# First version of a fused DLRM tower: embedding gather, three-layer cross network and top MLP, hand-synchronised over five engines with a per-batch-tile loop

A Trainium2 kernel in raw Bass, reviewed for correctness before it was run.

## The reference

~~~python
import numpy as np
import jax
import jax.numpy as jnp
def _softmax(x, axis=-1):
    return jax.nn.softmax(x, axis=axis)
def _gelu(x):
    return jax.nn.gelu(x, approximate=True)
def _silu(x):
    return jax.nn.silu(x)
def _sigmoid(x):
    return jax.nn.sigmoid(x)
def _layernorm(x, axis=-1, eps=1e-05):
    m = jnp.mean(x, axis=axis, keepdims=True)
    v = jnp.var(x, axis=axis, keepdims=True)
    return (x - m) / jnp.sqrt(v + eps)
def _scatter_add(tgt, idx, src, axis=0):
    return tgt.at[idx].add(src)
def _segment_sum(src, seg, n):
    return jax.ops.segment_sum(src, seg, n)
kernel_name = 'mk_dlrm_tower_d1_rec_r8_1ddd2b'
def setup_inputs(seed: int=0):
    np.random.seed(seed)
    _w = jnp.asarray
    def _rec_inputs():
        import jax
        import jax.numpy as jnp
        _tk = jax.random.key(seed)
        dense_ctx = jax.random.normal(jax.random.fold_in(_tk, 190), (512, 16), jnp.float32)
        ids = jnp.stack([jax.random.randint(jax.random.fold_in(_tk, 200 + f), (512,), 0, v, jnp.int32) for f, v in enumerate([1000, 1250, 1250, 12500, 125000, 12500, 1250, 125000, 1250, 12500, 1000, 12500, 1250, 12500, 1250, 12500, 125000, 12500, 125000, 12500, 125000, 1000, 12500, 12500, 1250, 1000, 125000, 1250, 125000, 12500, 1000, 1250, 1000, 1250, 125000, 1000, 1000, 1250, 1250])], axis=1)
        tbl_0 = 0.05 * jax.random.normal(jax.random.fold_in(_tk, 500 + 0), (1000, 16), jnp.float32)
        tbl_1 = 0.05 * jax.random.normal(jax.random.fold_in(_tk, 500 + 1), (1250, 16), jnp.float32)
        tbl_2 = 0.05 * jax.random.normal(jax.random.fold_in(_tk, 500 + 2), (1250, 16), jnp.float32)
        tbl_3 = 0.05 * jax.random.normal(jax.random.fold_in(_tk, 500 + 3), (12500, 16), jnp.float32)
        tbl_4 = 0.05 * jax.random.normal(jax.random.fold_in(_tk, 500 + 4), (125000, 16), jnp.float32)
        tbl_5 = 0.05 * jax.random.normal(jax.random.fold_in(_tk, 500 + 5), (12500, 16), jnp.float32)
        tbl_6 = 0.05 * jax.random.normal(jax.random.fold_in(_tk, 500 + 6), (1250, 16), jnp.float32)
        tbl_7 = 0.05 * jax.random.normal(jax.random.fold_in(_tk, 500 + 7), (125000, 16), jnp.float32)
        tbl_8 = 0.05 * jax.random.normal(jax.random.fold_in(_tk, 500 + 8), (1250, 16), jnp.float32)
        tbl_9 = 0.05 * jax.random.normal(jax.random.fold_in(_tk, 500 + 9), (12500, 16), jnp.float32)
        tbl_10 = 0.05 * jax.random.normal(jax.random.fold_in(_tk, 500 + 10), (1000, 16), jnp.float32)
        tbl_11 = 0.05 * jax.random.normal(jax.random.fold_in(_tk, 500 + 11), (12500, 16), jnp.float32)
        tbl_12 = 0.05 * jax.random.normal(jax.random.fold_in(_tk, 500 + 12), (1250, 16), jnp.float32)
        tbl_13 = 0.05 * jax.random.normal(jax.random.fold_in(_tk, 500 + 13), (12500, 16), jnp.float32)
        tbl_14 = 0.05 * jax.random.normal(jax.random.fold_in(_tk, 500 + 14), (1250, 16), jnp.float32)
        tbl_15 = 0.05 * jax.random.normal(jax.random.fold_in(_tk, 500 + 15), (12500, 16), jnp.float32)
        tbl_16 = 0.05 * jax.random.normal(jax.random.fold_in(_tk, 500 + 16), (125000, 16), jnp.float32)
        tbl_17 = 0.05 * jax.random.normal(jax.random.fold_in(_tk, 500 + 17), (12500, 16), jnp.float32)
        tbl_18 = 0.05 * jax.random.normal(jax.random.fold_in(_tk, 500 + 18), (125000, 16), jnp.float32)
        tbl_19 = 0.05 * jax.random.normal(jax.random.fold_in(_tk, 500 + 19), (12500, 16), jnp.float32)
        tbl_20 = 0.05 * jax.random.normal(jax.random.fold_in(_tk, 500 + 20), (125000, 16), jnp.float32)
        tbl_21 = 0.05 * jax.random.normal(jax.random.fold_in(_tk, 500 + 21), (1000, 16), jnp.float32)
        tbl_22 = 0.05 * jax.random.normal(jax.random.fold_in(_tk, 500 + 22), (12500, 16), jnp.float32)
        tbl_23 = 0.05 * jax.random.normal(jax.random.fold_in(_tk, 500 + 23), (12500, 16), jnp.float32)
        tbl_24 = 0.05 * jax.random.normal(jax.random.fold_in(_tk, 500 + 24), (1250, 16), jnp.float32)
        tbl_25 = 0.05 * jax.random.normal(jax.random.fold_in(_tk, 500 + 25), (1000, 16), jnp.float32)
        tbl_26 = 0.05 * jax.random.normal(jax.random.fold_in(_tk, 500 + 26), (125000, 16), jnp.float32)
        tbl_27 = 0.05 * jax.random.normal(jax.random.fold_in(_tk, 500 + 27), (1250, 16), jnp.float32)
        tbl_28 = 0.05 * jax.random.normal(jax.random.fold_in(_tk, 500 + 28), (125000, 16), jnp.float32)
        tbl_29 = 0.05 * jax.random.normal(jax.random.fold_in(_tk, 500 + 29), (12500, 16), jnp.float32)
        tbl_30 = 0.05 * jax.random.normal(jax.random.fold_in(_tk, 500 + 30), (1000, 16), jnp.float32)
        tbl_31 = 0.05 * jax.random.normal(jax.random.fold_in(_tk, 500 + 31), (1250, 16), jnp.float32)
        tbl_32 = 0.05 * jax.random.normal(jax.random.fold_in(_tk, 500 + 32), (1000, 16), jnp.float32)
        tbl_33 = 0.05 * jax.random.normal(jax.random.fold_in(_tk, 500 + 33), (1250, 16), jnp.float32)
        tbl_34 = 0.05 * jax.random.normal(jax.random.fold_in(_tk, 500 + 34), (125000, 16), jnp.float32)
        tbl_35 = 0.05 * jax.random.normal(jax.random.fold_in(_tk, 500 + 35), (1000, 16), jnp.float32)
        tbl_36 = 0.05 * jax.random.normal(jax.random.fold_in(_tk, 500 + 36), (1000, 16), jnp.float32)
        tbl_37 = 0.05 * jax.random.normal(jax.random.fold_in(_tk, 500 + 37), (1250, 16), jnp.float32)
        tbl_38 = 0.05 * jax.random.normal(jax.random.fold_in(_tk, 500 + 38), (1250, 16), jnp.float32)
        _rk = jax.random.fold_in(_tk, 7)
        W_top1 = 0.05 * jax.random.normal(jax.random.fold_in(_tk, 801), (400, 512), jnp.float32)
        W_top2 = 0.0441942 * jax.random.normal(jax.random.fold_in(_tk, 802), (512, 256), jnp.float32)
        W_top3 = 0.0625 * jax.random.normal(jax.random.fold_in(_tk, 803), (256, 1), jnp.float32)
        b_top1 = jnp.zeros((512,), jnp.float32)
        b_top2 = jnp.zeros((256,), jnp.float32)
        return (dense_ctx, ids, tbl_0, tbl_1, tbl_2, tbl_3, tbl_4, tbl_5, tbl_6, tbl_7, tbl_8, tbl_9, tbl_10, tbl_11, tbl_12, tbl_13, tbl_14, tbl_15, tbl_16, tbl_17, tbl_18, tbl_19, tbl_20, tbl_21, tbl_22, tbl_23, tbl_24, tbl_25, tbl_26, tbl_27, tbl_28, tbl_29, tbl_30, tbl_31, tbl_32, tbl_33, tbl_34, tbl_35, tbl_36, tbl_37, tbl_38, W_top1, b_top1, W_top2, b_top2, W_top3)
    dense_ctx, ids, tbl_0, tbl_1, tbl_2, tbl_3, tbl_4, tbl_5, tbl_6, tbl_7, tbl_8, tbl_9, tbl_10, tbl_11, tbl_12, tbl_13, tbl_14, tbl_15, tbl_16, tbl_17, tbl_18, tbl_19, tbl_20, tbl_21, tbl_22, tbl_23, tbl_24, tbl_25, tbl_26, tbl_27, tbl_28, tbl_29, tbl_30, tbl_31, tbl_32, tbl_33, tbl_34, tbl_35, tbl_36, tbl_37, tbl_38, W_top1, b_top1, W_top2, b_top2, W_top3 = _rec_inputs()
    def _L0_rec_setup():
        import jax, jax.numpy as jnp
        import numpy as np
        B, F0, D = (256, 39, 16)
        CROSS = [128, 128, 128]
        key = jax.random.key(seed)
        k0, k1, k2, k3 = jax.random.split(key, 4)
        inputs = jax.random.normal(k0, (B, F0, D), dtype=jnp.float32)
        f0 = jax.random.normal(k1, (F0 * F0, CROSS[0]), dtype=jnp.float32) * 0.05
        f1 = jax.random.normal(k2, (CROSS[0] * F0, CROSS[1]), dtype=jnp.float32) * 0.05
        f2 = jax.random.normal(k3, (CROSS[1] * F0, CROSS[2]), dtype=jnp.float32) * 0.05
        return {'inputs': inputs, 'f0': f0, 'f1': f1, 'f2': f2}
    _L0_rec_all = _L0_rec_setup()
    _L0_rec_in = {k: v for k, v in _L0_rec_all.items() if k in ('f0', 'f1', 'f2')}
    del _L0_rec_all
    return {'dense_ctx': dense_ctx, 'ids': ids, 'tbl_0': tbl_0, 'tbl_1': tbl_1, 'tbl_2': tbl_2, 'tbl_3': tbl_3, 'tbl_4': tbl_4, 'tbl_5': tbl_5, 'tbl_6': tbl_6, 'tbl_7': tbl_7, 'tbl_8': tbl_8, 'tbl_9': tbl_9, 'tbl_10': tbl_10, 'tbl_11': tbl_11, 'tbl_12': tbl_12, 'tbl_13': tbl_13, 'tbl_14': tbl_14, 'tbl_15': tbl_15, 'tbl_16': tbl_16, 'tbl_17': tbl_17, 'tbl_18': tbl_18, 'tbl_19': tbl_19, 'tbl_20': tbl_20, 'tbl_21': tbl_21, 'tbl_22': tbl_22, 'tbl_23': tbl_23, 'tbl_24': tbl_24, 'tbl_25': tbl_25, 'tbl_26': tbl_26, 'tbl_27': tbl_27, 'tbl_28': tbl_28, 'tbl_29': tbl_29, 'tbl_30': tbl_30, 'tbl_31': tbl_31, 'tbl_32': tbl_32, 'tbl_33': tbl_33, 'tbl_34': tbl_34, 'tbl_35': tbl_35, 'tbl_36': tbl_36, 'tbl_37': tbl_37, 'tbl_38': tbl_38, 'W_top1': W_top1, 'b_top1': b_top1, 'W_top2': W_top2, 'b_top2': b_top2, 'W_top3': W_top3, 'L0_rec_f0': _L0_rec_in['f0'], 'L0_rec_f1': _L0_rec_in['f1'], 'L0_rec_f2': _L0_rec_in['f2']}
def reference(dense_ctx, ids, tbl_0, tbl_1, tbl_2, tbl_3, tbl_4, tbl_5, tbl_6, tbl_7, tbl_8, tbl_9, tbl_10, tbl_11, tbl_12, tbl_13, tbl_14, tbl_15, tbl_16, tbl_17, tbl_18, tbl_19, tbl_20, tbl_21, tbl_22, tbl_23, tbl_24, tbl_25, tbl_26, tbl_27, tbl_28, tbl_29, tbl_30, tbl_31, tbl_32, tbl_33, tbl_34, tbl_35, tbl_36, tbl_37, tbl_38, W_top1, b_top1, W_top2, b_top2, W_top3, L0_rec_f0, L0_rec_f1, L0_rec_f2):
    import jax
    import jax.numpy as jnp
    def _L0_rec_ref(inputs, f0, f1, f2):
        import jax, jax.numpy as jnp
        import numpy as np
        B, F0, D = (256, 39, 16)
        CROSS = [128, 128, 128]
        filters = [f0, f1, f2]
        x0 = inputs
        xk = inputs
        outs = []
        for W in filters:
            b, f, d = x0.shape
            g = xk.shape[1]
            z = jnp.einsum('bfd,bgd->bfgd', x0, xk).reshape(b, f * g, d)
            cur = jnp.einsum('bpd,pm->bmd', z, W)
            outs.append(cur)
            xk = cur
        result = jnp.concatenate(outs, axis=1)
        return jnp.sum(result, axis=-1)
    e = jnp.stack([tbl_0[ids[:, 0]], tbl_1[ids[:, 1]], tbl_2[ids[:, 2]], tbl_3[ids[:, 3]], tbl_4[ids[:, 4]], tbl_5[ids[:, 5]], tbl_6[ids[:, 6]], tbl_7[ids[:, 7]], tbl_8[ids[:, 8]], tbl_9[ids[:, 9]], tbl_10[ids[:, 10]], tbl_11[ids[:, 11]], tbl_12[ids[:, 12]], tbl_13[ids[:, 13]], tbl_14[ids[:, 14]], tbl_15[ids[:, 15]], tbl_16[ids[:, 16]], tbl_17[ids[:, 17]], tbl_18[ids[:, 18]], tbl_19[ids[:, 19]], tbl_20[ids[:, 20]], tbl_21[ids[:, 21]], tbl_22[ids[:, 22]], tbl_23[ids[:, 23]], tbl_24[ids[:, 24]], tbl_25[ids[:, 25]], tbl_26[ids[:, 26]], tbl_27[ids[:, 27]], tbl_28[ids[:, 28]], tbl_29[ids[:, 29]], tbl_30[ids[:, 30]], tbl_31[ids[:, 31]], tbl_32[ids[:, 32]], tbl_33[ids[:, 33]], tbl_34[ids[:, 34]], tbl_35[ids[:, 35]], tbl_36[ids[:, 36]], tbl_37[ids[:, 37]], tbl_38[ids[:, 38]]], axis=1)
    z = _L0_rec_ref(e, L0_rec_f0, L0_rec_f1, L0_rec_f2)
    z = z.reshape(z.shape[0], -1)
    h = jnp.concatenate([z, dense_ctx], axis=1)
    h = jnp.maximum(h @ W_top1 + b_top1, 0.0)
    h = jnp.maximum(h @ W_top2 + b_top2, 0.0)
    y = h @ W_top3
    return y
_drawn_inputs = setup_inputs
def setup_inputs(seed=0):
    import zlib
    import numpy as np
    out = dict(_drawn_inputs(seed))
    spreads = {'b_top1': (0.0, 0.6), 'b_top2': (0.0, 0.1)}
    factors = {'tbl_0': 4.593,
     'tbl_1': 5.155,
     'tbl_2': 5.023,
     'tbl_3': 4.905,
     'tbl_4': 4.878,
     'tbl_5': 5.109,
     'tbl_6': 4.906,
     'tbl_7': 4.78,
     'tbl_8': 4.949,
     'tbl_9': 4.424,
     'tbl_10': 4.877,
     'tbl_11': 4.765,
     'tbl_12': 4.492,
     'tbl_13': 4.493,
     'tbl_14': 4.725,
     'tbl_15': 4.924,
     'tbl_16': 5.169,
     'tbl_17': 4.747,
     'tbl_18': 4.815,
     'tbl_19': 5.303,
     'tbl_20': 5.017,
     'tbl_21': 4.696,
     'tbl_22': 4.456,
     'tbl_23': 4.802,
     'tbl_24': 4.504,
     'tbl_25': 4.468,
     'tbl_26': 5.062,
     'tbl_27': 4.918,
     'tbl_28': 4.463,
     'tbl_29': 4.828,
     'tbl_30': 5.002,
     'tbl_31': 4.539,
     'tbl_32': 4.792,
     'tbl_33': 4.65,
     'tbl_34': 4.544,
     'tbl_35': 4.587,
     'tbl_36': 4.71,
     'tbl_37': 4.894,
     'tbl_38': 5.054,
     'L0_rec_f1': 4.938,
     'L0_rec_f2': 8.0}
    for name, (base, spread) in spreads.items():
        noise = np.random.default_rng([zlib.crc32(name.encode()), seed]).standard_normal(out[name].shape)
        drawn = base * np.exp(spread * noise) if base else spread * noise
        out[name] = jnp.asarray(drawn.astype(out[name].dtype))
    for name, factor in factors.items():
        out[name] = (out[name] * factor).astype(out[name].dtype)
    return out
~~~

## The kernel

A first version; none has passed the check yet.

The kernel gathers 39 embeddings per row and splits them into three exact bf16 parts. It runs a software pipeline over sixteen 32-row chunks in which each compute engine walks the same twenty positions per chunk, with lookahead. Layer 0 uses cyclic shifts so that each unordered pair is computed once. Layer 1 uses float32r hi/lo products, and layer 2 sums over the embedding axis first through a masked product. The MLP runs once per 128 rows at the end of every fourth slot.

~~~python
import concourse.bass as bass
from concourse import mybir
from contextlib import ExitStack
F0, D, MAPS = 39, 16, 128
B, CB, SB = 512, 32, 8
CHUNKS = B // CB
COLS = CB * D
SUBS = CB // SB
BT, PER_BT = 128, 128 // CB
PARTS = 3
XR = PARTS * F0
SHIFTS = (F0 + 1) // 2
T0 = (SHIFTS + 2) // 3
T0_ROWS = [min(3, SHIFTS - 3 * t) * F0 for t in range(T0)]
FG = (F0 + 3) // 4
FG_ROWS = [32 * min(4, F0 - 4 * i) for i in range(FG)]
GG = MAPS // 32
HALVES = 2 * FG
RING = 4
H1, H2 = 512, 256
SEL_A = 0
SEL_B = SEL_A + 3 * F0
SEL_F = SEL_B + T0 * 3 * F0
SEL_3 = SEL_F + FG * 128
IDB = SEL_3 + F0 + 1
SEL_COLS = IDB + 128
def dlrm_tower(nc, dense_t, ids, tables, w0a, w0b, w1, w2, wt1, wt1d, wt2, wt3, bt1, bt2, sel, eye_mask, y):
    fp32, bf16, f32r, i32 = mybir.dt.float32, mybir.dt.bfloat16, mybir.dt.float32r, mybir.dt.int32
    ALU, ACT, AX = mybir.AluOpType, mybir.ActivationFunctionType, mybir.AxisListType
    with ExitStack() as ctx:
        def sb(name, shape, dt=fp32):
            return ctx.enter_context(nc.sbuf_tensor(name, shape, dt))
        def bank(name):
            return ctx.enter_context(nc.psum_tensor(name, [128, 512], fp32))
        def sem(name):
            return ctx.enter_context(nc.semaphore(name))
        sel_sb = sb("sel_sb", [128, SEL_COLS], bf16)
        sel_a = sel_sb[0:XR, SEL_A:SEL_A + 3 * F0]
        eye_sb = sb("eye_sb", [128, 128 + SB])
        eye = eye_sb[:, 0:128]
        mask = eye_sb[:, 128:128 + SB]
        w0_sb = sb("w0_sb", [3 * F0, T0, MAPS])
        w1_hi = sb("w1_hi", [128, FG * GG, MAPS], f32r)
        w1_lo = sb("w1_lo", [128, FG * GG, MAPS], f32r)
        w2_sb = sb("w2_sb", [128, F0, MAPS])
        wt1_sb = sb("wt1_sb", [128, 3, H1])
        wt1d_sb = sb("wt1d_sb", [D, H1])
        wt2_sb = sb("wt2_sb", [128, H1 // 128, H2])
        wt3_sb = sb("wt3_sb", [128, H2 // 128])
        bt1_sb = sb("bt1_sb", [128, H1 // 128])
        bt2_sb = sb("bt2_sb", [128, H2 // 128])
        dense_sb = sb("dense_sb", [D, B])
        ids_sb = sb("ids_sb", [128, B // BT, F0], i32)
        ids_now = sb("ids_now", [128, F0], i32)
        e_sb = sb("e_sb", [128, F0, D])
        e_rest = sb("e_rest", [128, D, F0])
        e_parts = sb("e_parts", [128, D, PARTS, F0], bf16)
        x0t = sb("x0t", [XR, 4, COLS], bf16)
        a_sb = sb("a_sb", [3 * F0, COLS])
        z0_sb = sb("z0_sb", [3 * F0, COLS])
        x1_sb = sb("x1_sb", [128, 2, COLS])
        x1_rep = sb("x1_rep", [128, 2, GG, COLS])
        z_sb = sb("z_sb", [128, RING, 2, COLS])
        z_hi = sb("z_hi", [128, RING, 2, COLS], f32r)
        z_lo = sb("z_lo", [128, RING, 2, COLS], f32r)
        x2_sb = sb("x2_sb", [128, COLS])
        x2t_sb = sb("x2t_sb", [128, 2, 128 + F0])
        diag_sb = sb("diag_sb", [128, 2, SB, F0])
        s_sb = sb("s_sb", [128, FG * GG, BT])
        out0 = sb("out0", [128, BT])
        out1 = sb("out1", [128, BT])
        out2 = sb("out2", [128, BT])
        h1_sb = sb("h1_sb", [128, H1 // 128, BT])
        h2_sb = sb("h2_sb", [128, H2 // 128, BT])
        y_sb = sb("y_sb", [1, BT])
        w0_raw = z_sb[0:3 * F0, :, :, :].rearrange("p r j c -> p (r j c)")
        w0a_raw = w0_raw[:, 0:T0 * MAPS].rearrange("p (t m) -> p t m", t=T0)
        w0b_raw = w0_raw[:, T0 * MAPS:2 * T0 * MAPS].rearrange("p (t m) -> p t m", t=T0)
        rep_ps = [bank("rep_ps0"), bank("rep_ps1")]
        pair_ps = bank("pair_ps")
        x1_ps = bank("x1_ps")
        x2_ps = [bank("x2_ps0"), bank("x2_ps1")]
        turn_ps = bank("turn_ps")
        s_ps = bank("s_ps")
        consts_in = sem("consts_in")
        ids_in = sem("ids_in")
        w0_in = sem("w0_in")
        w1_in = sem("w1_in")
        late_in = sem("late_in")
        ids_moved = sem("ids_moved")
        e_in = sem("e_in")
        e_split = sem("e_split")
        e_step = sem("e_step")
        w0_ready = sem("w0_ready")
        w1_hi_ready = sem("w1_hi_ready")
        w1_lo_ready = sem("w1_lo_ready")
        turned = sem("turned")
        x0t_ready = sem("x0t_ready")
        a_done = sem("a_done")
        a_ready = sem("a_ready")
        pair_done = sem("pair_done")
        z0_ready = sem("z0_ready")
        x1_done = sem("x1_done")
        x1_ready = sem("x1_ready")
        x1_spread = [sem("x1_spread0"), sem("x1_spread1")]
        rep_done = sem("rep_done")
        z_ready = sem("z_ready")
        z_hi_ready = sem("z_hi_ready")
        z_lo_pool = sem("z_lo_pool")
        z_lo_dve = sem("z_lo_dve")
        l1_done = sem("l1_done")
        x2_ready = sem("x2_ready")
        sum0_done = sem("sum0_done")
        sum1_done = sem("sum1_done")
        x2t_done = sem("x2t_done")
        x2t_ready = sem("x2t_ready")
        diag_ready = sem("diag_ready")
        s_done = sem("s_done")
        s_ready = sem("s_ready")
        out2_done = sem("out2_done")
        out2_ready = sem("out2_ready")
        h1_done = sem("h1_done")
        h1_ready = sem("h1_ready")
        h2_done = sem("h2_done")
        h2_ready = sem("h2_ready")
        y_done = sem("y_done")
        y_ready = sem("y_ready")
        y_stored = sem("y_stored")
        LATE = 8
        SPREADS = 16 * GG * 4
        def exists(t, k):
            return not isinstance(t, int) or 0 <= 4 * t + k < CHUNKS
        def slots(eng, one):
            for k in (-2, -1, 0):
                one(0, k)
            with eng.Fori(0, B // BT - 1) as t:
                for k in range(1, PER_BT + 1):
                    one(t, k)
            for k in range(1, PER_BT + 1):
                one(B // BT - 1, k)
        block = ctx.enter_context(nc.Block())
        @block.sync
        def _(sp):
            sp.dma_start(sel_sb[:, :], sel).then_inc(consts_in, 16)
            sp.dma_start(eye_sb[:, :], eye_mask).then_inc(consts_in, 16)
            sp.dma_start(w0a_raw, w0a).then_inc(w0_in, 16)
            sp.dma_start(w0b_raw, w0b).then_inc(w0_in, 16)
            sp.dma_start(s_sb[:, :, :], w1).then_inc(w1_in, 16)
            sp.dma_start(w2_sb[:, :, :], w2).then_inc(late_in, 16)
            sp.dma_start(wt1_sb[:, :, :], wt1).then_inc(late_in, 16)
            sp.dma_start(wt1d_sb[:, :], wt1d).then_inc(late_in, 16)
            sp.dma_start(wt2_sb[:, :, :], wt2).then_inc(late_in, 16)
            sp.dma_start(wt3_sb[:, :], wt3).then_inc(late_in, 16)
            sp.dma_start(bt1_sb[:, :], bt1).then_inc(late_in, 16)
            sp.dma_start(bt2_sb[:, :], bt2).then_inc(late_in, 16)
            sp.dma_start(dense_sb[:, :], dense_t).then_inc(late_in, 16)
            def value(x):
                return x if isinstance(x, int) else sp.snap(x)
            def slot(t, k):
                n = k + 1
                if exists(t, n):
                    x1_count, z_count = value(4 * t + n + 1), value(HALVES * 4 * t + HALVES * (n - 1))
                    sp.wait_ge(x1_ready, x1_count)
                    if not isinstance(t, int) or 4 * t + n >= 2:
                        sp.wait_ge(z_ready, z_count)
                    for j in range(GG):
                        for r in range(4):
                            sp.dma_start(x1_rep[32 * r:32 * r + 32, n % 2, j, :],
                                         x1_sb[32 * j:32 * j + 32, n % 2, :]).then_inc(x1_spread[n % 2], 16)
                if k == PER_BT:
                    row, y_count, stored_count = value(t * BT), value(t + 1), value(16 * t + 16)
                    sp.wait_ge(y_ready, y_count)
                    sp.dma_start(y[:, bass.ds(row, BT)], y_sb[:, :]).then_inc(y_stored, 16)
                    sp.wait_ge(y_stored, stored_count)
            slots(sp, slot)
        @block.gpsimd
        def _(pool):
            pool.dma_start(ids_sb[:, :, :], ids).then_inc(ids_in, 16)
            pool.wait_ge(ids_in, 16)
            def gather(t, part):
                if part == 0:
                    if not isinstance(t, int) or t > 0:
                        pool.wait_ge(e_in, 16 * F0 * t)
                        pool.wait_ge(e_split, t)
                    nc.gpsimd.tensor_copy(ids_now[:, :], ids_sb[:, bass.ds(t, 1), :].rearrange("p a f -> p (a f)"))\
                        .then_inc(ids_moved, 1)
                    return
                for f in range(3 * part - 3, min(3 * part, F0)):
                    pool.indirect_dma_start(
                        out=e_sb[:, f, :], out_offset=None, in_=tables[f],
                        in_offset=bass.IndirectOffsetOnAxis(ap=ids_now[:, f:f + 1], axis=0)).then_inc(e_in, 16)
            gather(0, 0)
            pool.wait_ge(ids_moved, 1)
            for part in range(1, HALVES):
                gather(0, part)
            def slot(t, k):
                for h in range(HALVES):
                    if k == 1 and h == 1 and exists(t, PER_BT):
                        pool.wait_ge(ids_moved, t + 2)
                    if exists(t, k + (h + 1) // HALVES):
                        n = HALVES * k + h + 1
                        pool.wait_ge(z_hi_ready, HALVES * 4 * t + n + 1)
                        if not isinstance(t, int) or HALVES * 4 * t + n >= RING:
                            pool.wait_ge(l1_done, HALVES * 4 * t + n + 1 - RING)
                        js = 2 - n % 2
                        nc.gpsimd.tensor_tensor(z_lo[:, n % RING, 0:js, :], z_sb[:, n % RING, 0:js, :],
                                                z_hi[:, n % RING, 0:js, :].bitcast(fp32),
                                                ALU.subtract).then_inc(z_lo_pool, 1)
                    if h % 3 == 1 and 4 <= h < 4 + 3 * SUBS and exists(t, k - 1):
                        s = (h - 4) // 3
                        pool.wait_ge(x2t_ready, SUBS * 4 * t + SUBS * (k - 1) + s + 1)
                        nc.gpsimd.tensor_tensor(
                            diag_sb[:, s % 2, :, :],
                            x2t_sb[:, s % 2, 128:128 + F0].rearrange("p (a f) -> p a f", a=1).broadcast_to([128, SB, F0]),
                            mask.rearrange("p (b a) -> p b a", a=1).broadcast_to([128, SB, F0]),
                            ALU.mult).then_inc(diag_ready, 1)
                    if k == 1 and exists(t, PER_BT):
                        gather(t + 1, h)
            slots(pool, slot)
        @block.scalar
        def _(act):
            act.wait_ge(w1_in, 16)
            nc.scalar.activation(w1_hi[:, :, :], s_sb[:, :, :], ACT.Copy).then_inc(w1_hi_ready, 1)
            def slot(t, k):
                for h in range(HALVES):
                    if exists(t, k + (h + 2) // HALVES):
                        n = HALVES * k + h + 2
                        act.wait_ge(z_ready, HALVES * 4 * t + n + 1)
                        if not isinstance(t, int) or HALVES * 4 * t + n >= RING:
                            act.wait_ge(l1_done, HALVES * 4 * t + n + 1 - RING)
                        nc.scalar.activation(z_hi[:, n % RING, :, :], z_sb[:, n % RING, :, :],
                                             ACT.Copy).then_inc(z_hi_ready, 1)
                    if h == 0 and exists(t, k - 1):
                        act.wait_ge(l1_done, HALVES * 4 * t + HALVES * k)
                        nc.scalar.activation(x2_sb[:, :], x2_ps[(k - 1) % 2][:, :], ACT.Copy).then_inc(x2_ready, 1)
                    if h % 3 == 0 and 3 <= h < 3 + 3 * SUBS and exists(t, k - 1):
                        s = (h - 3) // 3
                        act.wait_ge(x2t_done, SUBS * 4 * t + SUBS * (k - 1) + s + 1)
                        nc.scalar.activation(x2t_sb[:, s % 2, :], turn_ps[:, 0:128 + F0], ACT.Copy)\
                            .then_inc(x2t_ready, 1)
                    if h % 3 == 0 and 6 <= h < 6 + 3 * SUBS and exists(t, k - 1):
                        s = (h - 6) // 3
                        act.wait_ge(s_done, SUBS * 4 * t + SUBS * (k - 1) + s + 1)
                        at = (k - 1) % PER_BT * CB + s * SB
                        nc.scalar.activation(s_sb[:, 0:F0, at:at + SB].rearrange("p f b -> p b f"),
                                             s_ps[:, 0:SB * F0].rearrange("p (b f) -> p b f", b=SB),
                                             ACT.Copy).then_inc(s_ready, 1)
                    if h == 14 and exists(t, k + 1):
                        act.wait_ge(x1_done, 4 * t + k + 2)
                        if not isinstance(t, int) or 4 * t + k + 1 >= 2:
                            act.wait_ge(x1_spread[(k + 1) % 2], SPREADS * (2 * t) + SPREADS * ((k + 1) // 2))
                            act.wait_ge(sum0_done, 4 * t + k)
                        nc.scalar.activation(x1_sb[:, (k + 1) % 2, :], x1_ps[:, :], ACT.Copy).then_inc(x1_ready, 1)
                    if h == 16 and exists(t, k + 2):
                        act.wait_ge(turned, 4 * t + k + 3)
                        nc.scalar.activation(
                            x0t[:, (k + 2) % 4, :].rearrange("p (s d b) -> p d s b", s=SUBS, d=D),
                            turn_ps[0:XR, :].rearrange("p (d s b) -> p d s b", d=D, s=SUBS),
                            ACT.Copy).then_inc(x0t_ready, 1)
                    if h == 19 and exists(t, k + 2):
                        act.wait_ge(a_done, 4 * t + k + 3)
                        nc.scalar.activation(a_sb[:, :], pair_ps[0:3 * F0, :], ACT.Copy).then_inc(a_ready, 1)
                    if k == PER_BT and h == 17:
                        act.wait_ge(out2_done, t + 1)
                        nc.scalar.activation(out2[:, :], s_ps[:, 0:BT], ACT.Copy).then_inc(out2_ready, 1)
                if k == PER_BT:
                    act.wait_ge(late_in, 16 * LATE)
                    act.wait_ge(h1_done, t + 1)
                    for m in range(H1 // 128):
                        last = nc.scalar.activation(h1_sb[:, m, :], turn_ps[:, m * BT:(m + 1) * BT], ACT.Relu,
                                                    bias=bt1_sb[:, m:m + 1])
                    last.then_inc(h1_ready, 1)
                    act.wait_ge(h2_done, t + 1)
                    for m in range(H2 // 128):
                        last = nc.scalar.activation(h2_sb[:, m, :], s_ps[:, m * BT:(m + 1) * BT], ACT.Relu,
                                                    bias=bt2_sb[:, m:m + 1])
                    last.then_inc(h2_ready, 1)
                    act.wait_ge(y_done, t + 1)
                    nc.scalar.activation(y_sb[:, :], turn_ps[0:1, 0:BT], ACT.Copy).then_inc(y_ready, 1)
            slots(act, slot)
        @block.vector
        def _(dve):
            dve.wait_ge(w0_in, 32)
            nc.vector.tensor_tensor(w0_sb[:, :, :], w0a_raw, w0b_raw, ALU.add).then_inc(w0_ready, 1)
            dve.wait_ge(w1_hi_ready, 1)
            nc.vector.tensor_tensor(w1_lo[:, :, :], s_sb[:, :, :], w1_hi[:, :, :].bitcast(fp32),
                                    ALU.subtract).then_inc(w1_lo_ready, 1)
            e_df = e_sb[:, :, :].rearrange("p f d -> p d f")
            def split(t, step):
                if step == 0:
                    dve.wait_ge(e_in, 16 * F0 * t + 16 * F0)
                    if not isinstance(t, int) or t > 0:
                        dve.wait_ge(turned, 4 * t)
                    nc.vector.tensor_copy(e_parts[:, :, 0, :], e_df).then_inc(e_step, 1)
                    dve.wait_ge(e_step, 3 * t + 1)
                if step == 1:
                    nc.vector.tensor_tensor(e_rest[:, :, :], e_df, e_parts[:, :, 0, :], ALU.subtract).then_inc(e_step, 1)
                    dve.wait_ge(e_step, 3 * t + 2)
                if step == 2:
                    nc.vector.tensor_copy(e_parts[:, :, 1, :], e_rest[:, :, :]).then_inc(e_step, 1)
                    dve.wait_ge(e_step, 3 * t + 3)
                if step == 3:
                    nc.vector.tensor_tensor(e_parts[:, :, 2, :], e_rest[:, :, :], e_parts[:, :, 1, :],
                                            ALU.subtract).then_inc(e_split, 1)
            for step in range(4):
                split(0, step)
            def slot(t, k):
                for h in range(HALVES):
                    if exists(t, k + (h + 2) // HALVES):
                        n = HALVES * k + h + 2
                        i, jp = n % HALVES // 2, n % 2
                        dve.wait_ge(rep_done, FG * 4 * t + n // 2 + 1)
                        if h == HALVES - 2:
                            at = k + 1
                            dve.wait_ge(x1_spread[at % 2], SPREADS * (2 * t) + SPREADS * (at // 2 + 1))
                        if not isinstance(t, int) or HALVES * 4 * t + n >= RING:
                            dve.wait_ge(z_hi_ready, HALVES * 4 * t + n + 1 - RING)
                            dve.wait_ge(z_lo_pool, HALVES * 4 * t + n + 1 - RING)
                        nc.vector.tensor_tensor(
                            z_sb[:, n % RING, :, :],
                            rep_ps[n // 2 % 2][:, :].rearrange("p (a c) -> p a c", a=1).broadcast_to([128, 2, COLS]),
                            x1_rep[:, (k + (h + 2) // HALVES) % 2, 2 * jp:2 * jp + 2, :],
                            ALU.mult).then_inc(z_ready, 1)
                    if h % 2 == 0 and h < 2 * T0 and exists(t, k + 1):
                        i = h // 2
                        rows = T0_ROWS[i]
                        dve.wait_ge(pair_done, T0 * 4 * t + T0 * (k + 1) + i + 1)
                        nc.vector.tensor_tensor(z0_sb[0:rows, :], pair_ps[0:rows, :], a_sb[0:rows, :],
                                                ALU.mult).then_inc(z0_ready, 1)
                    if h % 2 == 1 and exists(t, k):
                        n = HALVES * k + h
                        dve.wait_ge(z_hi_ready, HALVES * 4 * t + n + 1)
                        if not isinstance(t, int) or HALVES * 4 * t + n >= RING:
                            dve.wait_ge(l1_done, HALVES * 4 * t + n + 1 - RING)
                        nc.vector.tensor_tensor(z_lo[:, n % RING, 1, :], z_sb[:, n % RING, 1, :],
                                                z_hi[:, n % RING, 1, :].bitcast(fp32),
                                                ALU.subtract).then_inc(z_lo_dve, 1)
                    if h == 3 and exists(t, k - 1):
                        at = (k - 1) % PER_BT * CB
                        dve.wait_ge(x1_ready, 4 * t + k)
                        nc.vector.tensor_reduce(
                            out0[:, at:at + CB].rearrange("p (s b) -> p s b", s=SUBS),
                            x1_sb[:, (k - 1) % 2, :].rearrange("p (s d b) -> p s b d", s=SUBS, d=D),
                            axis=AX.X, op=ALU.add).then_inc(sum0_done, 1)
                    if h == 7 and exists(t, k - 1):
                        at = (k - 1) % PER_BT * CB
                        dve.wait_ge(x2_ready, 4 * t + k)
                        nc.vector.tensor_reduce(
                            out1[:, at:at + CB].rearrange("p (s b) -> p s b", s=SUBS),
                            x2_sb[:, :].rearrange("p (s d b) -> p s b d", s=SUBS, d=D),
                            axis=AX.X, op=ALU.add).then_inc(sum1_done, 1)
                    if k == 2 and exists(t, PER_BT) and h in (5, 7, 9, 11):
                        split(t + 1, (h - 5) // 2)
            slots(dve, slot)
        @block.tensor
        def _(pe):
            pe.wait_ge(consts_in, 32)
            def slot(t, k):
                for h in range(HALVES):
                    i = h // 2
                    if h % 2 == 0 and exists(t, k + (i + 2) // FG):
                        g = FG * k + i + 2
                        at = (k + (i + 2) // FG) % 4
                        f = (i + 2) % FG
                        if g % FG == 0:
                            pe.wait_ge(x0t_ready, 4 * t + k + 2)
                        if not isinstance(t, int) or FG * 4 * t + g >= 2:
                            pe.wait_ge(z_ready, HALVES * 4 * t + 2 * (g - 1))
                        nc.tensor.matmul(rep_ps[g % 2][:, :], sel_sb[0:XR, SEL_F + 128 * f:SEL_F + 128 * (f + 1)],
                                         x0t[:, at, :], start=True, stop=True).then_inc(rep_done, 1)
                    if h % 2 == 0 and 1 <= i <= T0 and exists(t, k + 1):
                        rows = T0_ROWS[i - 1]
                        pe.wait_ge(z0_ready, T0 * 4 * t + T0 * (k + 1) + i)
                        if i == 1:
                            pe.wait_ge(w0_ready, 1)
                            if not isinstance(t, int) or 4 * t + k + 1 > 0:
                                pe.wait_ge(x1_ready, 4 * t + k + 1)
                        mm = nc.tensor.matmul(x1_ps[:, :], w0_sb[0:rows, i - 1, :], z0_sb[0:rows, :],
                                              start=(i == 1), stop=(i == T0))
                        if i == T0:
                            mm.then_inc(x1_done, 1)
                    if h % 2 == 0 and i < T0 and exists(t, k + 1):
                        rows = T0_ROWS[i]
                        if i == 0:
                            pe.wait_ge(a_ready, 4 * t + k + 2)
                        nc.tensor.matmul(pair_ps[0:rows, :],
                                         sel_sb[0:XR, SEL_B + 3 * F0 * i:SEL_B + 3 * F0 * i + rows],
                                         x0t[:, (k + 1) % 4, :], start=True, stop=True).then_inc(pair_done, 1)
                    if h % 3 == 2 and 2 <= h < 2 + 3 * SUBS and exists(t, k - 1):
                        s = (h - 2) // 3
                        if s == 0:
                            pe.wait_ge(x2_ready, 4 * t + k)
                            if exists(t, k + 1):
                                pe.wait_ge(x0t_ready, 4 * t + k + 2)
                        else:
                            pe.wait_ge(x2t_ready, SUBS * 4 * t + SUBS * (k - 1) + s)
                        nc.tensor.transpose(turn_ps[:, 0:128], x2_sb[:, 128 * s:128 * s + 128], eye)
                        nc.tensor.matmul(turn_ps[:, 128:128 + F0], x0t[:, (k - 1) % 4, 128 * s:128 * s + 128],
                                         sel_sb[0:XR, SEL_3:SEL_3 + F0], start=True, stop=True).then_inc(x2t_done, 1)
                    if h % 3 == 2 and 5 <= h < 5 + 3 * SUBS and exists(t, k - 1):
                        s = (h - 5) // 3
                        pe.wait_ge(diag_ready, SUBS * 4 * t + SUBS * (k - 1) + s + 1)
                        if s > 0:
                            pe.wait_ge(s_ready, SUBS * 4 * t + SUBS * (k - 1) + s)
                        nc.tensor.matmul(s_ps[:, 0:SB * F0], x2t_sb[:, s % 2, 0:128],
                                         diag_sb[:, s % 2, :, :].rearrange("p b f -> p (b f)"),
                                         start=True, stop=True).then_inc(s_done, 1)
                    if h == 15 and exists(t, k + 2):
                        q = (k + 2) % 4
                        if q == 0:
                            pe.wait_ge(e_split, t + (k + 2) // 4 + 1)
                        if exists(t, k - 1):
                            pe.wait_ge(x2t_ready, SUBS * 4 * t + SUBS * k)
                        for d in range(D):
                            mm = nc.tensor.matmul(turn_ps[0:XR, CB * d:CB * (d + 1)],
                                                  e_parts[CB * q:CB * (q + 1), d, :, :].rearrange("p a f -> p (a f)"),
                                                  sel_sb[CB * q:CB * (q + 1), IDB + CB * q:IDB + CB * (q + 1)],
                                                  start=True, stop=True)
                        mm.then_inc(turned, 1)
                    if h == 18 and exists(t, k + 2):
                        pe.wait_ge(x0t_ready, 4 * t + k + 3)
                        nc.tensor.matmul(pair_ps[0:3 * F0, :], sel_a, x0t[:, (k + 2) % 4, :],
                                         start=True, stop=True).then_inc(a_done, 1)
                    if k == PER_BT and h in (16, 17):
                        if h == 16:
                            pe.wait_ge(late_in, 16 * LATE)
                            pe.wait_ge(s_ready, SUBS * 4 * t + SUBS * PER_BT)
                        for f in (range(0, F0 // 2) if h == 16 else range(F0 // 2, F0)):
                            mm = nc.tensor.matmul(s_ps[:, 0:BT], w2_sb[:, f, :], s_sb[:, f, :],
                                                  start=(f == 0), stop=(f == F0 - 1))
                        if h == 17:
                            mm.then_inc(out2_done, 1)
                    if exists(t, k):
                        n = HALVES * k + h
                        if n == 0 and isinstance(t, int) and t == 0:
                            pe.wait_ge(w1_lo_ready, 1)
                        pe.wait_ge(z_lo_pool, HALVES * 4 * t + n + 1)
                        if h % 2 == 1:
                            pe.wait_ge(z_lo_dve, FG * 4 * t + (n + 1) // 2)
                        rows = FG_ROWS[i]
                        for jj in range(2):
                            w = GG * i + 2 * (h % 2) + jj
                            acc = x2_ps[k % 2][:, :]
                            hi, lo = z_hi[0:rows, n % RING, jj, :], z_lo[0:rows, n % RING, jj, :]
                            nc.tensor.matmul(acc, w1_hi[0:rows, w, :], hi, start=(w == 0), stop=False)
                            nc.tensor.matmul(acc, w1_hi[0:rows, w, :], lo, start=False, stop=False)
                            mm = nc.tensor.matmul(acc, w1_lo[0:rows, w, :], hi, start=False,
                                                  stop=(w == FG * GG - 1))
                        mm.then_inc(l1_done, 1)
                if k == PER_BT:
                    pe.wait_ge(out2_ready, t + 1)
                    pe.wait_ge(sum1_done, 4 * t + 4)
                    for m in range(H1 // 128):
                        cols = slice(m * 128, (m + 1) * 128)
                        to = turn_ps[:, m * BT:(m + 1) * BT]
                        nc.tensor.matmul(to, wt1_sb[:, 0, cols], out0[:, :], start=True, stop=False)
                        nc.tensor.matmul(to, wt1_sb[:, 1, cols], out1[:, :], start=False, stop=False)
                        nc.tensor.matmul(to, wt1_sb[:, 2, cols], out2[:, :], start=False, stop=False)
                        mm = nc.tensor.matmul(to, wt1d_sb[:, cols], dense_sb[:, bass.ds(t * BT, BT)],
                                              start=False, stop=True)
                    mm.then_inc(h1_done, 1)
                    pe.wait_ge(h1_ready, t + 1)
                    for m in range(H2 // 128):
                        for q in range(H1 // 128):
                            mm = nc.tensor.matmul(s_ps[:, m * BT:(m + 1) * BT], wt2_sb[:, q, m * 128:(m + 1) * 128],
                                                  h1_sb[:, q, :], start=(q == 0), stop=(q == H1 // 128 - 1))
                    mm.then_inc(h2_done, 1)
                    pe.wait_ge(h2_ready, t + 1)
                    for q in range(H2 // 128):
                        mm = nc.tensor.matmul(turn_ps[0:1, 0:BT], wt3_sb[:, q:q + 1], h2_sb[:, q, :],
                                              start=(q == 0), stop=(q == H2 // 128 - 1))
                    mm.then_inc(y_done, 1)
            slots(pe, slot)
def constants():
    import numpy as np
    import ml_dtypes
    sel = np.zeros((128, SEL_COLS), ml_dtypes.bfloat16)
    f = np.arange(F0)
    for part in range(PARTS):
        rows = part * F0 + f
        for s in range(3):
            sel[rows, SEL_A + s * F0 + f] = 1
        for s in range(SHIFTS):
            sel[part * F0 + (f + s) % F0, SEL_B + s * F0 + f] = 1
        for field in range(F0):
            sel[part * F0 + field, SEL_F + 32 * field:SEL_F + 32 * (field + 1)] = 1
        sel[rows, SEL_3 + f] = 1
    sel[np.arange(128), IDB + np.arange(128)] = 1
    eye_mask = np.zeros((128, 128 + SB), np.float32)
    eye_mask[np.arange(128), np.arange(128)] = 1
    eye_mask[np.arange(128), 128 + np.arange(128) % SB] = 1
    return sel, eye_mask
def kernel(dense_ctx, ids, W_top1, b_top1, W_top2, b_top2, W_top3, L0_rec_f0, L0_rec_f1, L0_rec_f2, **tables):
    import numpy as np
    import concourse.bacc as bacc
    from concourse.bass_utils import run_bass_kernel_spmd
    sel, eye_mask = constants()
    f = np.arange(F0)
    def pair_rows(w, mirrored):
        out = np.zeros((3 * F0, T0, MAPS), np.float32)
        for s in range(1 if mirrored else 0, SHIFTS):
            g = (f + s) % F0
            out[s % 3 * F0 + f, s // 3] = w[g * F0 + f if mirrored else f * F0 + g]
        return out
    f0, f1, f2 = (np.asarray(a) for a in (L0_rec_f0, L0_rec_f1, L0_rec_f2))
    padded = np.zeros((4 * FG, MAPS, MAPS), np.float32)
    padded[0:F0] = f1.reshape(F0, MAPS, MAPS)
    arrays = {
        "dense_t": np.asarray(dense_ctx).T,
        "ids_in": np.asarray(ids).reshape(B // BT, BT, F0).transpose(1, 0, 2),
        "w0a": pair_rows(f0, False),
        "w0b": pair_rows(f0, True),
        "w1": padded.reshape(FG, 4, GG, 32, MAPS).transpose(1, 3, 0, 2, 4).reshape(128, FG * GG, MAPS),
        "w2": f2.reshape(F0, MAPS, MAPS).transpose(1, 0, 2),
        "wt1": np.asarray(W_top1)[0:3 * MAPS].reshape(3, MAPS, H1).transpose(1, 0, 2),
        "wt1d": np.asarray(W_top1)[3 * MAPS:],
        "wt2": np.asarray(W_top2).reshape(H1 // 128, 128, H2).transpose(1, 0, 2),
        "wt3": np.asarray(W_top3).reshape(H2 // 128, 128).T,
        "bt1": np.asarray(b_top1).reshape(H1 // 128, 128).T,
        "bt2": np.asarray(b_top2).reshape(H2 // 128, 128).T,
        "sel": sel,
        "eye_mask": eye_mask,
    }
    for i in range(F0):
        arrays[f"tbl_{i}"] = np.asarray(tables[f"tbl_{i}"])
    arrays = {"in_" + n: np.ascontiguousarray(a) for n, a in arrays.items()}
    nc = bacc.Bacc("TRN2", target_bir_lowering=False, num_devices=1)
    a = {n: nc.dram_tensor(n, x.shape, mybir.dt.from_np(x.dtype), kind="ExternalInput").ap() for n, x in arrays.items()}
    y = nc.dram_tensor("out_y", (1, B), mybir.dt.float32, kind="ExternalOutput").ap()
    dlrm_tower(nc, a["in_dense_t"], a["in_ids_in"], [a[f"in_tbl_{i}"] for i in range(F0)], a["in_w0a"], a["in_w0b"],
               a["in_w1"], a["in_w2"], a["in_wt1"], a["in_wt1d"], a["in_wt2"], a["in_wt3"], a["in_bt1"], a["in_bt2"],
               a["in_sel"], a["in_eye_mask"], y)
    r = run_bass_kernel_spmd(nc, [arrays], core_ids=[0])
    return r.results[0]["out_y"].reshape(B, 1)
~~~

## The check

The check is the build for the chip, then a run in the instruction-level simulator with its race detector on. The run must end, and the outputs must be finite and agree with the reference within bounds. The ways it can end:

A. it passes
B. a data race: two accesses to the same memory (SBUF, PSUM or DRAM) that nothing orders, a PSUM bank conflict among them
C. a semaphore race: a wait that different increments can meet, or an increment or clear that is not ordered with a wait and can change what the wait sees
D. deadlock or hang: instructions wait on each other for ever, whether the build finds the cycle, the simulator stops, or the run times out
E. NaN or inf turns up in an output or on the way
F. wrong values: finite, but they differ from the reference by more than the check allows
G. a read of memory that was never written or still holds another tile's data, or an access out of bounds
H. the build refuses the kernel: no space, an operand or instruction that the hardware rules do not allow, or a check of the builder such as low-precision accumulation
I. the chip stops the program with an error

## The review, before the run

Notation: c = 4t+k is the slot, and a position is 20c+h.

**Space.** The SBUF tensors sum to about 203,000 bytes per partition. The Trainium skill's SBUF page gives about 208 KiB usable, so they fit. PSUM takes exactly eight banks, and about 45 semaphores are used.

**z ring (4 halves), the busiest handshake.**
- DVE writes half N at position N-2, ACT rounds it at N-2, Pool subtracts at N-1, and PE consumes at N.
- DVE waits `z_hi_ready` and `z_lo_pool` for half N-4. ACT and Pool wait `l1_done` for half N-4. All of these come from earlier positions.
- `z_lo_dve` counts odd halves: `FG * 4 * t + (n + 1) // 2` is ten per chunk, which matches.
- One reuse has no semaphore at some positions. DVE's `z_lo[..., 1, :]` subtract reads `z_sb` half N-4, and DVE itself overwrites that half two positions later. At h = 15, 17 and 19 no PE round trip falls between. This is read-then-write in order on one FIFO engine, not a read-after-write, so it should hold.

**rep_ps.** Group G goes to bank G%2 after `z_ready >= 2(G-1)`, that is, both halves of G-2. Safe.

**pair_ps, z0_sb, a_sb.** Pair i is issued after PE waits for z0 part i-1. z0_sb is rewritten only after `pair_done` i, which PE posts after x1 matmul i-1. `a_done` follows the last z0 wait. Safe.

**turn_ps.**
- The transposes, the `turned` matmuls, h1 and y all share this bank.
- Slots 14 to 16 lack the h=15 wait. Slot 15's first transpose is still covered, because `diag_ready` for s=3 already implies `x2t_ready`. `x2_ready` also follows it on ACT.
- After the tail, the next write waits `x2_ready`, which ACT posts after the y copy.

**s_ps.** At s=0 there is no `s_ready` wait. `diag_ready` depends on `x2t_ready` at ACT h=3, after the previous slot's h=15 copy. Ordered.

**x1_sb, x1_rep.**
- Each chunk adds 16·16 = 256 to the semaphore of its parity.
- DVE's target is 256·(2t + at//2 + 1), and ACT's reuse target is 256·(N//2). Both are full totals.
- The next same-parity batch is held back by `z_ready >= 20(N-1)`, so no partial DMA counts can mix.

**out0, out1.** DVE rewrites out0 at slot 4t+5, h=3. At h=2 it waited `rep_done >= 10c+3`, whose matmul PE issues after the tail. Ordered.

**y_sb.** ACT has no direct wait on the store. SP waits `y_stored` before it issues later spreads, and ACT waits on those spreads, directly or through DVE's `z_ready`. Ordered.

**Gather.** `ids_now` and `e_sb` are reused after `e_in >= 624(t+1)` and `e_split >= t+1`. `e_parts` is reused after `turned >= 4(t+1)`. DVE steps that read their own output wait on `e_step`.

**Raw weights parked in z_sb and s_sb.** The first z write follows `w0_ready` through PE. The first s copy follows `w1_lo_ready` through `l1_done`.

**Deadlock.** Cross-engine waits point to an earlier position. Same-position waits (among them DVE z to ACT, PE pair to DVE z0, DVE z_lo to PE) follow a consistent order inside the position. SP issues the spread before it blocks on y. The prologue slots -2 to 0 and the epilogue to slot 16 give matching counts.

**Uninitialised data.** Columns 96 to 127 of group 9 in `sel` are zero, so `rep_ps` is fully written and `padded` covers field 39. Reads of pair_ps use the written rows (117 or 78).

**Layout.** Shifts 0 to 19 of 39 cover each unordered pair once. The w1 partition 32r+g' matches x1_rep. Columns are (s d b), and `mask` uses p%8. The w2, W_top1 and output orders agree.

**Numerics.** The three bf16 parts restore fp32 closely, and float32r drops only lo·lo. Accumulation groups in one bank are sequential; the Trainium skill's PSUM page warns only about groups open at once.

**Least trust.** The unsemaphored DVE reuse of `z_sb`, then the builder's view of float32r outputs from Pool and of K=32 matmuls starting at partition 96. The skill's TensorE page allows that start.

Chances: A 0.57, B 0.12, C 0.03, D 0.05, E 0.01, F 0.07, G 0.03, H 0.10, I 0.02.

Forecast: A

## The result

The version failed with a data race.

~~~text
RaceCondition: Single-core race (core 0)
WRITE(z_sb) without proper synchronization with prior op READ(z_sb) which is DVE instruction #43, but this WRITE is only synchronized with DVE instructions through #39.
Prior Instruction I-2321 : DVE TensorTensor wait:S[l1_done]>=10 out=[dt.float32r@z_lo_set+1536:[[4096, 128], [1, 512]]] in=[dt.float32@z_sb_set+1536:[[4096, 128], [1, 512]], dt.float32@z_hi_set+1536:[[4096, 128], [1, 512]]] op=AluOpType.subtract  update:S[z_lo_dve]++1
Current Instruction I-2329 : DVE TensorTensor wait:S[z_lo_pool]>=14 out=[dt.float32@z_sb_set+1024:[[4096, 128], [1, 1024]]] in=[dt.float32@rep_ps0_set:[[512, 128], [0, 2], [1, 512]], dt.float32@x1_rep_set+1024:[[4096, 128], [1, 1024]]] op=AluOpType.mult  update:S[z_ready]++1
~~~

## The repair

A later version passed the same check. Against the failing version:

~~~diff
--- before.py
+++ after.py
@@ -72,7 +72,7 @@
         out2 = sb("out2", [128, BT])
         h1_sb = sb("h1_sb", [128, H1 // 128, BT])
         h2_sb = sb("h2_sb", [128, H2 // 128, BT])
-        y_sb = sb("y_sb", [1, BT])
+        y_sb = sb("y_sb", [1, B])
         w0_raw = z_sb[0:3 * F0, :, :, :].rearrange("p r j c -> p (r j c)")
         w0a_raw = w0_raw[:, 0:T0 * MAPS].rearrange("p (t m) -> p t m", t=T0)
         w0b_raw = w0_raw[:, T0 * MAPS:2 * T0 * MAPS].rearrange("p (t m) -> p t m", t=T0)
@@ -154,25 +154,18 @@
             sp.dma_start(bt1_sb[:, :], bt1).then_inc(late_in, 16)
             sp.dma_start(bt2_sb[:, :], bt2).then_inc(late_in, 16)
             sp.dma_start(dense_sb[:, :], dense_t).then_inc(late_in, 16)
-            def value(x):
-                return x if isinstance(x, int) else sp.snap(x)
             def slot(t, k):
                 n = k + 1
                 if exists(t, n):
-                    x1_count, z_count = value(4 * t + n + 1), value(HALVES * 4 * t + HALVES * (n - 1))
-                    sp.wait_ge(x1_ready, x1_count)
-                    if not isinstance(t, int) or 4 * t + n >= 2:
-                        sp.wait_ge(z_ready, z_count)
+                    sp.wait_ge(x1_ready, 4 * t + n + 1)
                     for j in range(GG):
                         for r in range(4):
                             sp.dma_start(x1_rep[32 * r:32 * r + 32, n % 2, j, :],
                                          x1_sb[32 * j:32 * j + 32, n % 2, :]).then_inc(x1_spread[n % 2], 16)
-                if k == PER_BT:
-                    row, y_count, stored_count = value(t * BT), value(t + 1), value(16 * t + 16)
-                    sp.wait_ge(y_ready, y_count)
-                    sp.dma_start(y[:, bass.ds(row, BT)], y_sb[:, :]).then_inc(y_stored, 16)
-                    sp.wait_ge(y_stored, stored_count)
             slots(sp, slot)
+            sp.wait_ge(y_ready, B // BT)
+            sp.dma_start(y, y_sb[:, :]).then_inc(y_stored, 16)
+            sp.wait_ge(y_stored, 16)
         @block.gpsimd
         def _(pool):
             pool.dma_start(ids_sb[:, :, :], ids).then_inc(ids_in, 16)
@@ -276,7 +269,8 @@
                                                     bias=bt2_sb[:, m:m + 1])
                     last.then_inc(h2_ready, 1)
                     act.wait_ge(y_done, t + 1)
-                    nc.scalar.activation(y_sb[:, :], turn_ps[0:1, 0:BT], ACT.Copy).then_inc(y_ready, 1)
+                    row = t * BT if isinstance(t, int) else act.snap(t * BT)
+                    nc.scalar.activation(y_sb[:, bass.ds(row, BT)], turn_ps[0:1, 0:BT], ACT.Copy).then_inc(y_ready, 1)
             slots(act, slot)
         @block.vector
         def _(dve):
@@ -316,6 +310,8 @@
                         if not isinstance(t, int) or HALVES * 4 * t + n >= RING:
                             dve.wait_ge(z_hi_ready, HALVES * 4 * t + n + 1 - RING)
                             dve.wait_ge(z_lo_pool, HALVES * 4 * t + n + 1 - RING)
+                            if n % 2 == 1:
+                                dve.wait_ge(z_lo_dve, FG * 4 * t + (n + 1 - RING) // 2)
                         nc.vector.tensor_tensor(
                             z_sb[:, n % RING, :, :],
                             rep_ps[n // 2 % 2][:, :].rearrange("p (a c) -> p a c", a=1).broadcast_to([128, 2, COLS]),
~~~

## Which parts matter

Each of these was run through the same check:

- only the part of the repair at lines 75 to 75 (from `y_sb = sb("y_sb", [1, BT])`) of the failing version: was refused by the build ("AssertionError: in_.size() = 512, out.size() = 128 in_.shape = (1, 512), out.shape = (1, 128) /   line 142, in dlrm_tower: @block.sync /   line 175, in _: slots(sp, slot)")
- only the part of the repair at lines 162 to 165 (from `x1_count, z_count = value(4 * t + n + 1), value(HALVES * 4 * t + HALVE`) of the failing version: failed with a data race, as before
- only the part of the repair at lines 170 to 176 (from `if k == PER_BT:`) of the failing version: was refused by the build ("AssertionError: in_.size() = 128, out.size() = 512 in_.shape = (1, 128), out.shape = (1, 512) /   line 528, in kernel: dlrm_tower(nc, a["in_dense_t"], a["in_ids_in"], [a[f"in_tbl_{i}"] for i in range(F0)], a["in_w0a"], a["in_w0b"], /   line 142, in dlrm_tower: @block.sync")
- only the part of the repair at lines 279 to 279 (from `nc.scalar.activation(y_sb[:, :], turn_ps[0:1, 0:BT], ACT.Copy).then_in`) of the failing version: was refused by the build ("IndexError: For AP AP { tensor: Py(0x7fdd0370fa60), offset: Int(0), ap: BoxedI64Pairs([[128, 1], [1, 128]]), const_val: None, runtime_checks: RuntimeChecks(None), dep_tracking_offset: None }, index DynSlice(start=RuntimeValue(val=BinaryOp(left=RuntimeValue(val=RegisterHandles(handles=(RegisterHandle(name="Activation_Activation_slots_fori_1339_i_snap_1342", engine=Activation),)), min_val=0, max_val=2, guaranteed_mod_val=0, out_of_modulus=1), right=RuntimeValue(val=128, min_val=128, max_val=128, guaranteed_mod_val=0, out_of_modulus=128), op=mult), min_val=")
- only the part of the repair at lines 319 to 319 (from `nc.vector.tensor_tensor(`) of the failing version: passed the check

## Why

**The fault.** Odd halves of the z ring have three readers, and the write that reuses the slot waits for only two of them.

- Pool's subtract covers `js = 2 - n % 2` columns blocks, so on an odd half it reads only block 0 of `z_sb`.
- DVE reads block 1 itself: `nc.vector.tensor_tensor(z_lo[:, n % RING, 1, :], z_sb[:, n % RING, 1, :], ...)`, which posts `z_lo_dve`.
- DVE's next write into that ring slot waits `z_hi_ready` (ACT's read) and `z_lo_pool` (Pool's read). It never waits `z_lo_dve`.

On an even half Pool reads both blocks, so `z_lo_pool` stands for the whole half. On an odd half it does not.

**The message, decoded.**

- The prior instruction waits `l1_done >= 10`, and `n + 1 - RING = 10` gives half n = 13. Its input offset 1536 is ring slot 1, block 1, and 13 % 4 = 1. DVE issues it at h = 13 of chunk 0.
- The current instruction waits `z_lo_pool >= 14`, so n = 17, also slot 1. DVE issues it at h = 15.

DVE's numbering can be counted from the code.

| Instructions | Numbers |
|---|---|
| two weight preparations, four split steps | #1–#6 |
| slot -1: seven z0 products, two z writes | #7–#15 |
| slot 0 through h = 13: 14 z writes, 7 z0 products, 7 z_lo subtracts | #16–#43 |

So #43 is the subtract of half 13, #44 is the write of half 16 and #45 is the failing write.

**Why "only through #39".** Counting back, #39 is the subtract of half 11. The write of half 17 waits `rep_done >= 9`. PE issues that matmul at h = 12, after its layer-1 matmuls of half 11, which waited `z_lo_dve >= 6`. That chain carries DVE's completion as far as half 11 and no further.

At earlier odd positions of a normal chunk the z0 product helps. For example, before the write at h = 13, DVE waited at h = 12 for a `pair_done` that PE posts after half 11. The z0 work stops after h = 12 (`h < 2 * T0`, T0 = 7), so h = 15 is the first reuse left bare.

**The repair.** The part at line 319 passed the check alone:

`if n % 2 == 1:` / `dve.wait_ge(z_lo_dve, FG * 4 * t + (n + 1 - RING) // 2)`

For n = 17 it waits for (17 + 1 - 4) // 2 = 7 increments: odd halves 1 to 13. Each chunk gives ten, so `FG * 4 * t` = 40 per four chunks keeps step. The added wait orders the write after the completion of the read; it is a real ordering, not a change that hides the access from the checker.

**Lines that have nothing to do with it.**

- Dropping the `z_ready` wait and the snapped values in SP (lines 162 to 165), run alone, failed with the same race.
- The changes at lines 75, 170 to 176 and 279 widen `y_sb` and store it once at the end. Each alone was refused by the build, because the sizes and the index range only agree when they are made together. The three together without line 319 were not run, but line 319 passes without them.

**Not settled.** No run shows the failing version's output values, nor the kernel on a chip.

## On a chip

Nothing shown settles it, though harm looks unlikely: the Trainium skill's TensorE page calls the VectorE queue strict FIFO, and one other VectorE instruction (#44) stands between the read and the overwrite. The skill's VectorE page measures stale data for a read after a write on that engine without a semaphore, and notes that an instruction not held starts before the earlier one has finished; it gives no measurement for a write in one instruction after a read in an earlier one.

## The review in hindsight

The review found the exact place and named it twice, including h = 15, then chose A with B at 0.12. The step that went wrong is "This is read-then-write in order on one FIFO engine, not a read-after-write, so it should hold." That argues from how the engine probably behaves, while the check is a race detector that wants a completion known through a semaphore wait or an explicit drain. Nothing the review cited says that in-order issue satisfies it.

The code gave a hint. `z_lo_dve` already existed and counted exactly this read, yet only PE waited on it. The DVE write listed waits for the other two readers and omitted this one.

The list "At h = 15, 17 and 19" was also short. In the last chunk `exists(t, k + 1)` is false, so there are no z0 waits. There the write at h = 3 replaces half 1, subtracted at h = 1, and its latest `rep_done` comes from PE's h = 0. No run shown reported a race there.

## What to carry to other kernels

When a ring slot is read by several engines, list every reader of every part of it, and check that the reusing write waits for each one, directly or through a chain of other engines' waits; a split such as `js = 2 - n % 2` moves part of the read to another engine's counter. In hand-synchronised code under this race detector, program order on VectorE did not count as ordering a write after that engine's own earlier read, even with one instruction between them. Trace which completion each wait really carries, and look where a round trip that used to cover the gap stops.
